# A change to a kernel

A Trainium2 kernel in raw Bass. Each change is traced through the code before it is run; then its result is given, and at the end why.

## The inputs

From the reference program:

~~~python
kernel_name = 'mk_gnn_resnorm_d1_gnn_r8_3a8f78'
_drawn_inputs = setup_inputs
def setup_inputs(seed: int=0):
    np.random.seed(seed)
    _w = jnp.asarray
    def _rec_inputs():
        import jax
        import jax.numpy as jnp
        _gk = jax.random.key(seed)
        x = -8.776e-05 + 1 * jax.random.normal(jax.random.fold_in(_gk, 1), (6250, 256), jnp.float32)
        _s = jax.random.randint(jax.random.fold_in(_gk, 2), (100000,), 0, 6250, jnp.int32)
        _d = jax.random.randint(jax.random.fold_in(_gk, 3), (100000,), 0, 6250, jnp.int32)
        _loop = jnp.arange(6250, dtype=jnp.int32)
        src = jnp.concatenate([_s, _d, _loop])
        dst = jnp.concatenate([_d, _s, _loop])
        _o = jnp.argsort(dst, stable=True)
        src = src[_o]
        dst = dst[_o]
        edge_type_16 = jax.random.randint(jax.random.fold_in(_gk, 12), (206250,), 0, 16, jnp.int32)
        edge_weight1 = jax.random.uniform(jax.random.fold_in(_gk, 13), (206250, 1), jnp.float32, 0.0, 0.999998)
        return (x, src, dst, edge_type_16, edge_weight1)
    x, src, dst, edge_type_16, edge_weight1 = _rec_inputs()
    def _L0_gnn_setup():
        import jax, jax.numpy as jnp
        import numpy as np
        N_NODES = 2500
        N_EDGES = 40000
        NUM_RELS = 16
        IN_FEAT = 256
        OUT_FEAT = 256
        key = jax.random.key(seed)
        k_h, k_w, k_n, k_s, k_d, k_r = jax.random.split(key, 6)
        h = jax.random.normal(k_h, (N_NODES, IN_FEAT), dtype=jnp.float32)
        weight = jax.random.normal(k_w, (NUM_RELS, IN_FEAT, OUT_FEAT), dtype=jnp.float32)
        norm = jax.random.uniform(k_n, (N_EDGES, 1), dtype=jnp.float32)
        src = jax.random.randint(k_s, (N_EDGES,), 0, N_NODES, dtype=jnp.int32)
        dst = jax.random.randint(k_d, (N_EDGES,), 0, N_NODES, dtype=jnp.int32)
        rel_type = jax.random.randint(k_r, (N_EDGES,), 0, NUM_RELS, dtype=jnp.int32)
        return {'h': h, 'weight': weight, 'norm': norm, 'src': src, 'dst': dst, 'rel_type': rel_type}
    _L0_gnn_all = _L0_gnn_setup()
    _L0_gnn_in = {k: v for k, v in _L0_gnn_all.items() if k in ('weight',)}
    del _L0_gnn_all
    return {'x': x, 'src': src, 'dst': dst, 'edge_type_16': edge_type_16, 'edge_weight1': edge_weight1, 'L0_gnn_weight': _L0_gnn_in['weight']}
def setup_inputs(seed=0):
    import zlib
    import numpy as np
    out = dict(_drawn_inputs(seed))
    spreads = {}
    factors = {}
    for name, (base, spread) in spreads.items():
        noise = np.random.default_rng([zlib.crc32(name.encode()), seed]).standard_normal(out[name].shape)
        drawn = base * np.exp(spread * noise) if base else spread * noise
        out[name] = jnp.asarray(drawn.astype(out[name].dtype))
    for name, factor in factors.items():
        out[name] = (out[name] * factor).astype(out[name].dtype)
    return out
~~~

## The kernel

This version passes the check below. Parts that the changes do not touch are left out, as marked.

~~~python
from collections import namedtuple
from contextlib import ExitStack
from itertools import count
from math import ceil, sqrt
import concourse.bass as bass
from concourse import mybir
ALU = mybir.AluOpType
ACT = mybir.ActivationFunctionType
AX_X = mybir.AxisListType.X
F32 = mybir.dt.float32
F32R = mybir.dt.float32r
I32 = mybir.dt.int32
P = 128
EPS = 1e-5
SB = 128
UNIT = 1
SPREAD = 3.9
def windows(nodes, edges):
    degree = edges / nodes
    sigma = sqrt(degree)
    tiles = ceil((degree * SB + SPREAD * sigma * sqrt(SB)) / P)
    spans = []
    for b in range(0, SB, UNIT):
        first = degree * b - SPREAD * sigma * sqrt(b)
        last = degree * (b + UNIT) + SPREAD * sigma * sqrt(b + UNIT)
        spans.append((max(0, int(first // P)), min(tiles - 1, int(last // P))))
    found = []
    for t in range(tiles):
        units = [b for b, (first, last) in enumerate(spans) if first <= t <= last]
        found.append((UNIT * units[0], UNIT * (units[-1] + 1)))
    return found
def part_windows(degree, nodes, tiles):
    sigma = sqrt(degree)
    found = []
    for j in range(tiles):
        hit = [b for b in range(nodes)
               if max(0, degree * b - SPREAD * sigma * sqrt(b)) // P <= j
               <= min(tiles - 1, (degree * (b + 1) + SPREAD * sigma * sqrt(b + 1) + P - 1) // P)]
        if hit:
            found.append((hit[0], hit[-1] + 1))
    return found
Step = namedtuple("Step", "row column first end parts")
def build(nc, x, src, dst, rel, norm, weight, out):
    N, F = x.shape
    E = src.shape[0]
    R = weight.shape[0]
    KH = F // P
    NB = ceil(N / SB)
    LAST = N - (NB - 1) * SB
    WIN = windows(N, E)
    CT = len(WIN)
    CE = CT * P
    GN = 512 // R
    GROUPS = SB // GN
    OPEN = 2
    RING = 11
    PARTS = ceil(N / GN)
    PT = 10
    BT = GROUPS * PT
    PART_EDGES = PT * P
    SHARED = 6
    DEGREE = E / N
    WMAX = max(end - first for first, end in WIN) * R
    FIRST_ENDS = (4, 9, 13, 17, 22, 26, 30, 34)
    SROW = 330
    SROWS = E // SROW
    SP = 125
    SC = SROWS // SP
    PACK = 125
    BOUNDS = PARTS - GROUPS
    HALF = BOUNDS // 2
    FIRST_AT, TOTAL_AT = 16, 212
    PAD_DST = 1 << 19
    assert FIRST_ENDS[-1] == CT - 1 <= BT - 1 and GROUPS % OPEN == 0 and PARTS == GROUPS * NB
    assert SROWS * SROW == E and SP * SC == SROWS and 2 * HALF == BOUNDS <= 192 and E % PACK == 0
    plan = [[Step(t, t, first, end, [(g, max(first, g * GN), min(end, (g + 1) * GN)) for g in range(GROUPS)
                                     if first < (g + 1) * GN and end > g * GN])
             for t, (first, end) in enumerate(WIN)]]
    for b in range(1, NB):
        steps = []
        for s in range(GROUPS):
            part, base = GROUPS * b + s, GN * s
            if part > GROUPS:
                steps.append(Step(PT * s, BT + s, base - SHARED, base, [(part - 1, base - SHARED, base)]))
            for j, (first, end) in enumerate(part_windows(DEGREE, min(GN, N - GN * part), PT)):
                steps.append(Step(PT * s + j, PT * s + j, base + first, base + end,
                                  [(part, base + first, base + end)]))
        plan.append(steps)
    LAST_TILES = len([1 for step in plan[NB - 1] if step.row >= BT - PT and step.column < BT])
    length = [len(steps) for steps in plan] + [BT, BT]
    start_of = [sum(length[:b]) for b in range(NB + 3)]
    flat = [(b, step) for b in range(NB) for step in plan[b]]
    opens, closes, row_done = {}, {}, {}
    for n, (b, step) in enumerate(flat):
        row_done[b, step.row] = n
        for part, _, _ in step.parts:
            opens.setdefault(part, n)
            closes[part] = n
    ends = [n for n, (b, step) in enumerate(flat)
            if (step.row in FIRST_ENDS if b == 0 else step.column >= BT or step.row % PT == 4) or n == len(flat) - 1]
    ends_before = [sum(1 for end in ends if end < n) for n in range(len(flat))]
    EVAC_LAG = 4
    HELPED = [b for b in range(4, NB - 1) if b % 3 == 1]
    HELPED_ROW = BT - PT + 6
    AT_ONCE = 8
    FETCH = (16, 32, 24, 32, 24)
    EASED = [b for b in range(6, NB - 1) if b % 4 == 2]
    EASED_ROW = BT - 2 * PT + 6
    EASE = (12,) * 6 + (8,) * 7
    SLOTS = 3
    CONVERT, TURN, COPY, KEYS = range(4)
    FIRST_PREPARE = (14, 15, 16, 17)
    SECOND_PREPARE = (1, 2, 4, 6)
    PREPARE = (18, 21, 26, 31)
    AHEAD = 2
    SEEK_ROW, SEEK_GATHER, SEEK_EDGE, SEEK_TURN, SEEK_TABLE, SEEK_COUNTS, SEEK_COPY = 2, 8, 10, 9, 11, 12, 13
    WEIGHTS_AT = {12 + n * 23 // R: n for n in range(R)}
    WEIGHTS_BEFORE = 2
    SURE = 8
    CONFIRM = 3
    PRODUCT_FROM = 6
    NORM_AT = 10
    ENDED_AT, TOTAL_STEP, FLAG_AT = 12, 14, 18
    def products_at(b, t):
        if b == NB - 1:
            return 2 if PRODUCT_FROM <= t < PRODUCT_FROM + KH * R // 2 else 0
        def upto(t):
            return 0 if t < PRODUCT_FROM else ceil(KH * R * (t - PRODUCT_FROM + 1) / (length[b] - PRODUCT_FROM))
        return upto(t) - upto(t - 1)
    DIRECT = 4
    ET = 125
    NT = E // ET
    NR = 125
    NN = N // NR
    assert NT * ET == E and NN * NR == N and KH * P == F and ET <= P
    acc = nc.dram_tensor("acc", [N, F], F32, kind="Internal").ap()
    packed = nc.dram_tensor("packed", [4, E + PART_EDGES], I32, kind="Internal").ap()
    norm_i = norm.rearrange("e a -> (e a)").bitcast(I32)
    with ExitStack() as ctx:
        def sb(name, shape, dt=F32):
            return ctx.enter_context(nc.sbuf_tensor(name, shape, dt))
        fast = ExitStack()
        def sbf(name, shape, dt=F32):
            return fast.enter_context(nc.sbuf_tensor(name, shape, dt))
        def sem(name):
            return ctx.enter_context(nc.semaphore(name))
# ... lines 147 to 151 left out
        bound_col = sb("bound_col", [P, 2])
        sample_i = sb("sample_i", [P, SC], I32)
        sample = sb("sample", [P, SC])
        below = sb("below", [P, SC, BOUNDS])
        hit_row = sb("hit_row", [P, 2])
        hit_row_i = sb("hit_row_i", [P, 2], I32)
        hit_cnt = sb("hit_cnt", [P, 2])
        first_edge = sb("first_edge", [P, 2])
        first_i = sb("first_i", [1, BOUNDS], I32)
        tiles_row = sb("tiles_row", [1, BOUNDS])
        tiles_i = sb("tiles_i", [1, BOUNDS], I32)
        tiles_of = sb("tiles_of", [P, BOUNDS])
        ones_row = sb("ones_row", [1, P])
        pad_i = sb("pad_i", [64, 2, PART_EDGES // 64], I32)
        raw = sb("raw", [BT, 4, P], I32)
        raw_f = sb("raw_f", [BT, 3, P])
        meta = sb("meta", [P, SLOTS, 4, BT])
        idx = sb("idx", [P, SLOTS, BT], I32)
        key_a = sb("key_a", [P, BT])
        key_all = sb("key_all", [P, BT])
        key = sb("key", [P, SLOTS, BT + GROUPS])
        key_in = sb("key_in", [P, BT + GROUPS])
        key_hit = sb("key_hit", [P, BT + GROUPS])
        tile_no = sb("tile_no", [P, PT])
        hits = sb("hits", [P, 1])
        total = sb("total", [P, 1])
        first_base = sb("first_base", [P, CT])
        first_width = sb("first_width", [P, CT])
        win_base = sb("win_base", [P, BT + GROUPS])
        win_width = sb("win_width", [P, BT + GROUPS])
        block_base = sb("block_base", [P, NB + 1])
        col_iota = sb("col_iota", [P, WMAX])
        rows = sb("rows", [P, BT, F])
        spread = sb("spread", [P, RING, WMAX])
        xr = sb("xr", [P, F])
        direct_idx = sb("direct_idx", [P, DIRECT], I32)
# ... lines 188 to 194 left out
        flag_i = sb("flag_i", [1, 1], I32)
        w_raw = sb("w_raw", [P, 2, KH, F])
        w_parts = sbf("w_parts", [P, R, KH, 2, F], F32R)
        a_hi = sbf("a_hi", [P, 2, KH, R, SB], F32R)
# ... lines 199 to 211 left out
        g_msgT = sb("g_msgT", [P, KH, P])
        g_mask = sb("g_mask", [P, R])
        g_y = sb("g_y", [P, F])
        g_eq = sb("g_eq", [P, P])
        g_dup = sb("g_dup", [P, P])
        g_ndup = sb("g_ndup", [P, 1])
        g_to = sb("g_to", [P, 1])
        g_toi = sb("g_toi", [P, 1], I32)
        n_stat = sb("n_stat", [P, 6])
        n_mv = sb("n_mv", [P, 2])
        n_std = sb("n_std", [P, 1])
        n_rstd = sb("n_rstd", [P, 1])
        n_out = sb("n_out", [P, F])
        ps_a = ctx.enter_context(nc.psum_tensor("ps_a", [P, OPEN, KH, GN * R], F32))
        ps_m = ctx.enter_context(nc.psum_tensor("ps_m", [P, 512], F32))
        ps_i = ctx.enter_context(nc.psum_tensor("ps_i", [P, 512], F32))
        ps_z = ctx.enter_context(nc.psum_tensor("ps_z", [P, 2, 512], F32))
        spare = rows[:, CT:BT, :].rearrange("p t f -> p (t f)")
        hit_dst = spare[:, 0:2 * SROW].bitcast(I32).rearrange("p (q e) -> p q e", q=2)
        bound_row, first_tile, first_near = (spare[:, n:n + BOUNDS]
                                             for n in range(2 * SROW, 2 * SROW + 3 * BOUNDS, BOUNDS))
        unused = below[:, :, :].rearrange("p c b -> p (c b)")
        near_rows, near_src = unused[:, 0:F], unused[0:1, 2 * F:2 * F + P].bitcast(I32)
        NODE = "an edge's source is a node's number, as the row gathers take it too"
        ease_rows, ease_src = unused[:, F:2 * F], unused[0:1, 2 * F + P:2 * F + 2 * P].bitcast(I32)
        hit_cmp = z_rows.rearrange("p n f -> p (n f)")[:, 0:2 * SROW].rearrange("p (q e) -> p q e", q=2)
        ps_f = ps_m[:, 256:512]
        iota = ps_i[:, 0:WMAX]
        ps_t = ps_m[:, 0:KH * P].rearrange("p (k e) -> p k e", k=KH)
        ps_d = ps_z[:, 1, 0:P]
        ps_r = ps_a[:, :, 0, :]
        ps_s = ps_z[:, 0, 0:F]
        general_weights_in = sem("general_weights_in")
        constants_made = sem("constants_made")
        acc_filled = sem("acc_filled")
        general_started = sem("general_started")
        tile_edges_in = sem("tile_edges_in")
        src_rows_in = sem("src_rows_in")
        dst_rows_in = sem("dst_rows_in")
        messages_turned = sem("messages_turned")
        messages_copied = sem("messages_copied")
        relation_multiplied = sem("relation_multiplied")
        relation_added = sem("relation_added")
# ... lines 255 to 285 left out
        spreads_made = sem("spreads_made")
        tiles_summed = sem("tiles_summed")
        a_upper_made = sem("a_upper_made")
        products_made = sem("products_made")
# ... lines 290 to 317 left out
        G = slice(0, ET)
        def wait(eng, s, b, per, more):
            if b * per + more > 0:
                eng.wait_ge(s, b * per + more)
        def blocks(eng, one):
            for k in range(NB + 2):
                one(k, k < NB, 1 <= k <= NB, 2 <= k)
        def signals(n):
            return ends_before[n] + 1 if n >= 0 else 0
        def prepared(b, t, step):
            if b == 0:
                return [1] if t == FIRST_PREPARE[step] else []
            found = [2] if b == 1 and t == SECOND_PREPARE[step] else []
            if t == PREPARE[step] and 3 <= b + AHEAD < NB:
                found.append(b + AHEAD)
            return found
        evacuated_at = {}
        for part, n in closes.items():
            evacuated_at.setdefault(n, []).append(part)
        def columns(b):
            return CT if b == 0 else BT
        def own_tiles(b):
            return [step.row for step in plan[b] if step.column < BT and not helped(b, step.row) and not eased(b, step.row)]
        def helped(b, row):
            return b in HELPED and row == HELPED_ROW
        def eased(b, row):
            return b in EASED and row == EASED_ROW
        def pair(row):
            return row // PT * (SURE // 2) + row % PT // 2
        def is_late(b, row):
            return row % PT >= SURE or (b == 0 and row == CT - 1)
# ... lines 349 to 355 left out
        def arrives(b, row):
            return late_in[row // PT] if is_late(b, row) else rows_in[pair(row)]
        def arrival(b, row):
            if is_late(b, row):
                return late_in[row // PT], 16 if row == CT - 1 else 32
            return rows_in[pair(row)], upto[b, row]
        def fast_sync(sp):
            def load_edges(b):
                for s in range(GROUPS):
                    n = GROUPS * (b - 1) + s
                    first = sp.value_load(first_i[0:1, n:n + 1], min_val=0, max_val=E)
                    sp.dma_start(raw[PT * s:PT * s + PT, :, :],
                                 packed[:, bass.ds(first, PART_EDGES)].rearrange("a (j p) -> j a p", p=P)).then_inc(
                                     edges_in, 16)
            def open_tile(b):
                if b > HELPED[0]:
                    sp.wait_ge(tiles_summed, signals(row_done[b - 3, HELPED_ROW]))
                n = GROUPS * b - 1
                first = sp.value_load(first_i[0:1, n:n + 1], min_val=0, max_val=E)
                sp.dma_start(near_src[:, :], packed[0:1, bass.ds(first + HELPED_ROW % PT * P, P)]).then_inc(
                    near_src_in, 16)
                sp.wait_ge(near_src_in, 16 * (HELPED.index(b) + 1))
# ... lines 378 to 391 left out
            def raw_left(b):
                sp.wait_ge(edges_converted, b)
                sp.wait_ge(edges_turned, b)
            def load_weights(n):
                if n >= 2:
                    sp.wait_ge(w_lower_made, n - 1)
                sp.dma_start(w_raw[:, n % 2, :, :], weight[n, :, :].rearrange("(k p) n -> p k n", p=P)).then_inc(
                    weights_in[n % 2], 16)
            sp.dma_start(direct_idx[:, :], src[0:DIRECT * P].rearrange("(j p) -> p j", p=P),
                         allow_slow_non_contiguous=True).then_inc(direct_idx_in, 16)
            for a, v in enumerate((src, dst, rel, norm_i)):
                sp.dma_start(raw[0:CT, a, :], v[0:CE].rearrange("(j p) -> j p", p=P)).then_inc(edges_in, 16)
            sp.dma_start(sample_i[0:SP, :], dst.rearrange("(p c e) -> p c e", c=SC, e=SROW)[:, :, 0],
                         allow_slow_non_contiguous=True).then_inc(samples_in, 16)
# ... lines 406 to 417 left out
            load_edges(3)
            for b in range(1, NB):
                if b + 3 < NB:
                    raw_left(b + 3)
                    load_edges(b + 3)
# ... lines 423 to 427 left out
                fetch_rows(b, 1)
            sp.wait_ge(rows_normalised, NB)
            EVEN = LAST // 16 * 16
            sp.dma_start(out[(NB - 1) * SB:N - LAST + EVEN, :], z_out[0:EVEN, :]).then_inc(rows_out, 16)
            sp.dma_start(out[N - LAST + EVEN:N, :], z_out[EVEN:LAST, :]).then_inc(rows_out, 16)
            flag = uncounted(sp)
            sp.wait_ge(rows_out, (NB + 1) * 16)
            return flag
        def fast_pool(pool):
            pool.memset(ident[:, :], 0.0).then_inc(constants_made, 1)
            pool.iota(bound_row[:, :], [[GN, BOUNDS]], base=SB, channel_multiplier=0,
                      allow_small_or_imprecise_dtypes=True).then_inc(constants_made, 1)
            pool.iota(bound_col[:, :], [[GN * HALF, 2]], base=SB, channel_multiplier=GN,
                      allow_small_or_imprecise_dtypes=True).then_inc(constants_made, 1)
            pool.wait_ge(constants_made, 3)
            pool.affine_select(out=ident[:, :], in_=ident[:, :], compare_op=ALU.not_equal, fill=1.0,
                               base=0, pattern=[[-1, P]], channel_multiplier=1).then_inc(constants_made, 1)
            pool.iota(tile_no[:, :], [[1, PT]], base=0, channel_multiplier=0,
                      allow_small_or_imprecise_dtypes=True).then_inc(constants_made, 1)
            pool.memset(pad_i[:, 0, :], 0).then_inc(padding_made, 1)
            pool.memset(pad_i[:, 1, :], PAD_DST).then_inc(padding_made, 1)
            pool.iota(block_base[:, :], [[SB * R, NB + 1]], base=0, channel_multiplier=0,
                      allow_small_or_imprecise_dtypes=True).then_inc(constants_made, 1)
            pool.iota(col_iota[:, :], [[1, WMAX]], base=1, channel_multiplier=0,
                      allow_small_or_imprecise_dtypes=True).then_inc(constants_made, 1)
            for width, t0, t1 in runs([(step.end - step.first) * R for step in plan[0]]):
                pool.memset(first_width[:, t0:t1], float(width)).then_inc(window_widths_made, 1)
            gathered = [pool.alloc_register(f"gathered{s}") for s in range(GROUPS)]
            def gather(b, row, arrived):
                index = direct_idx[:, row:row + 1] if b == 0 and row < DIRECT else idx[:, b % SLOTS, row:row + 1]
                pool.indirect_dma_start(rows[:, row, :], None, x,
                                        bass.IndirectOffsetOnAxis(ap=index, axis=0)).then_inc(arrived, 16)
            def confirm(s):
                pool.wait_ge(late_in[s], gathered[s])
                pool.sem_inc(optional_rows_in, 1)
            def buffers_left(b, row):
                used = [row_done[b - 1, r] for r in range(row, row + 5) if (b - 1, r) in row_done]
                if used:
                    pool.wait_ge(tiles_summed, signals(max(used)))
            def gather_first():
                pool.wait_ge(direct_idx_in, 16)
                for t in range(CT):
                    if t == DIRECT:
                        pool.wait_ge(keys_made, 1)
                    if t == SEEK_GATHER:
                        pool.wait_ge(hit_row_made, 1)
                        for q in range(2):
                            pool.indirect_dma_start(hit_dst[0:HALF, q, :], None, dst.rearrange("(r e) -> r e", e=SROW),
                                                    bass.IndirectOffsetOnAxis(ap=hit_row_i[0:HALF, q:q + 1], axis=0),
                                                    bounds_check=SROWS - 1, oob_is_err=False).then_inc(hit_row_in, 16)
                    gather(0, t, arrives(0, t))
                for s in range(GROUPS):
                    pool.reg_mov(gathered[s], 32 if PT * s + PT <= CT else 16)
            def gather_block(b):
                pool.wait_ge(keys_made, b + 1)
                for row in own_tiles(b):
                    s, j = row // PT, row % PT
                    n = GROUPS * (b - 1) + s
                    if row % 5 == 0:
                        buffers_left(b, row)
                    if j == CONFIRM and n > 0:
                        confirm((s - 1) % GROUPS)
                    if j < SURE:
                        gather(b, row, arrives(b, row))
                    elif j == SURE:
                        tiles = pool.value_load(tiles_i[0:1, n:n + 1], min_val=-BOUNDS * P, max_val=BOUNDS * P)
                        with pool.If(tiles > SURE):
                            gather(b, row, late_in[s])
                            pool.reg_add(gathered[s], gathered[s], 16)
                            with pool.If(tiles > SURE + 1):
                                gather(b, row + 1, late_in[s])
                                pool.reg_add(gathered[s], gathered[s], 16)
            gather_first()
            pool.wait_ge(tile_counts_ready, 1)
            for b in range(1, NB):
                gather_block(b)
        def fast_vector(dve):
            seek_step = count(1)
            key_step = count(1)
            def done(ins):
                ins.then_inc(seek_steps, 1)
                dve.wait_ge(seek_steps, next(seek_step))
            def seek_samples():
                dve.wait_ge(samples_in, 16)
                done(dve.tensor_copy(sample[0:SP, :], sample_i[0:SP, :]))
                for c in range(SC):
                    dve.tensor_scalar(below[0:SP, c, :], bound_row[0:SP, :], sample[0:SP, c:c + 1], None,
                                      ALU.is_gt).then_inc(samples_compared, 1)
            B = slice(0, HALF)
            def seek_row():
                dve.wait_ge(samples_counted, 1)
                done(dve.tensor_scalar(hit_row[B, :], ps_f[B, 0:2], -1.0, 0.0, ALU.add, ALU.max))
                dve.tensor_copy(hit_row_i[B, :], hit_row[B, :]).then_inc(hit_row_made, 1)
            def seek_edge():
                dve.wait_ge(hit_row_in, 32)
                for q in range(2):
                    done(dve.tensor_scalar(hit_cmp[B, q, :], hit_dst[B, q, :], bound_col[B, q:q + 1], None, ALU.is_lt))
                    done(dve.reduce_sum(hit_cnt[B, q:q + 1], hit_cmp[B, q, :], axis=AX_X))
                dve.scalar_tensor_tensor(out=first_edge[B, :], in0=hit_row[B, :], scalar=float(SROW),
                                         in1=hit_cnt[B, :], op0=ALU.mult, op1=ALU.add).then_inc(first_edge_made, 1)
            def seek_table():
                dve.wait_ge(first_edge_turned, 2)
                done(dve.tensor_scalar(first_near[0:1, :], ps_f[0:1, FIRST_AT:FIRST_AT + BOUNDS], 1.0 / P,
                                       (1.0 - P) / (2 * P), ALU.mult, ALU.add))
                done(dve.tensor_scalar(first_tile[0:1, :], first_near[0:1, :], float(1 << 23), None, ALU.add))
                done(dve.tensor_scalar(first_near[0:1, :], first_tile[0:1, :], float(-(1 << 23)), None, ALU.add))
                dve.tensor_scalar(first_i[0:1, :], first_near[0:1, :], float(P), None, ALU.mult).then_inc(
                    first_edges_ready, 1)
                done(dve.tensor_tensor(tiles_row[0:1, 0:BOUNDS - 1], first_near[0:1, 1:BOUNDS],
                                       first_near[0:1, 0:BOUNDS - 1], ALU.subtract))
                done(dve.memset(tiles_row[0:1, BOUNDS - 1:BOUNDS], float(LAST_TILES)))
                dve.sem_inc(tile_counts_made, 1)
                dve.tensor_copy(tiles_i[0:1, :], tiles_row[0:1, :]).then_inc(tile_counts_ready, 1)
            def seek_copy():
                later = sorted({step.column: step for step in plan[2]}.items())
                for column, step in later:
                    dve.memset(win_base[:, column:column + 1], float(step.first * R - 1)).then_inc(window_bases_made, 1)
                    dve.memset(win_width[:, column:column + 1], float((step.end - step.first) * R)).then_inc(
                        window_bases_made, 1)
                dve.wait_ge(window_bases_made, len(first_runs) + 3 + 2 * len(later))
                dve.wait_ge(tile_counts_spread, 1)
                dve.tensor_copy(tiles_of[:, :], ps_f[:, FIRST_AT:FIRST_AT + BOUNDS]).then_inc(tile_counts_copied, 1)
            def key_done(ins):
                ins.then_inc(key_steps, 1)
                dve.wait_ge(key_steps, next(key_step))
            def count_keys(upto, width, k):
                key_done(dve.tensor_tensor(key_in[:, 0:upto], key[:, k, 0:upto], width[:, :], ALU.is_le))
                key_done(dve.scalar_tensor_tensor(out=key_hit[:, 0:upto], in0=key[:, k, 0:upto], scalar=1.0,
                                                  in1=key_in[:, 0:upto], op0=ALU.is_ge, op1=ALU.mult))
                key_done(dve.reduce_sum(hits[:, :], key_hit[:, 0:upto], axis=AX_X))
                dve.tensor_tensor(total[:, :], total[:, :], hits[:, :], ALU.add).then_inc(blocks_counted, 1)
            def first_keys():
                dve.wait_ge(edges_copied, 1)
                m = meta[:, 0, :, 0:CT]
                dve.tensor_copy(idx[:, 0, 0:CT], m[:, 0, :]).then_inc(keys_made, 1)
                key_done(dve.scalar_tensor_tensor(out=key_a[:, 0:CT], in0=m[:, 1, :], scalar=float(R), in1=m[:, 2, :],
                                                  op0=ALU.mult, op1=ALU.add))
                key_done(dve.scalar_tensor_tensor(out=key[:, 0, 0:CT], in0=key_a[:, 0:CT], scalar=block_base[:, 0:1],
                                                  in1=first_base[:, :], op0=ALU.subtract, op1=ALU.subtract))
                count_keys(CT, first_width, 0)
            def keys(b):
# ... lines 569 to 584 left out
                for s in range(GROUPS):
                    n = GROUPS * (b - 1) + s
                    key_done(dve.scalar_tensor_tensor(out=key[:, k, PT * s:PT * s + PT], in0=tile_no[:, :],
                                                      scalar=tiles_of[:, n:n + 1], in1=key_all[:, PT * s:PT * s + PT],
                                                      op0=ALU.is_lt, op1=ALU.mult))
                count_keys(BT + GROUPS, win_width, k)
            def normalise(b):
                wait(dve, products_made, b, 1, -1)
                wait(dve, own_rows_in, b, 16, -16)
                dve.tensor_tensor(z_own[:, :], xr[:, :], ps_z[:, b % 2, 0:F], ALU.add).then_inc(upper_added, 1)
                wait(dve, upper_added, b, 1, -1)
                dve.tensor_tensor(z[:, :], z_own[:, :], ps_z[:, b % 2, F:2 * F], ALU.add).then_inc(residual_added, 1)
                wait(dve, residual_added, b, 1, -1)
                dve.bn_stats(z_stat[:, :], z[:, :]).then_inc(variance_steps, 1)
                wait(dve, variance_steps, b, 2, -3)
                dve.bn_aggr(z_mv[:, :], z_stat[:, :]).then_inc(variance_steps, 1)
                wait(dve, deviation_made, b, 1, -1)
                dve.reciprocal(z_rstd[:, :], z_std[:, :]).then_inc(rstd_made, 1)
                wait(dve, rstd_made, b, 1, -1)
                wait(dve, rows_out, b, 16, -32)
                dve.tensor_scalar(z_out[:, :], z[:, :], z_mv[:, 0:1], z_rstd[:, :],
                                  ALU.subtract, ALU.mult).then_inc(rows_normalised, 1)
            def lower_part(part):
                b, g = part // GROUPS, part % GROUPS
                for h in range(KH):
                    dve.wait_ge(a_upper_made, KH * part + h + 1)
                    nodes = min(GN, N - GN * part)
                    at_g = slice(g * GN, g * GN + nodes)
                    dve.tensor_tensor(a_lo[:, b % 2, h, :, at_g],
                                      ps_a[:, g % OPEN, h, 0:nodes * R].rearrange("p (n r) -> p r n", r=R),
                                      a_hi[:, b % 2, h, :, at_g].bitcast(F32), ALU.subtract).then_inc(
                                          a_lower_made, 1)
            def tile_block(b, sums, products, rows_):
                for t in range(length[b]):
                    n = start_of[b] + t
                    if b == NB - 2 and t == ENDED_AT:
                        dve.wait_ge(blocks_counted, NB)
                        dve.sem_inc(count_ended, 1)
                    if b == NB - 2 and t == FLAG_AT:
                        dve.wait_ge(flag_steps, 1)
                        dve.tensor_scalar(flag_f[:, :], ps_f[0:1, TOTAL_AT:TOTAL_AT + 1], float(E), None,
                                          ALU.not_equal).then_inc(flag_steps, 1)
                        dve.wait_ge(flag_steps, 2)
                        dve.tensor_copy(flag_i[:, :], flag_f[:, :]).then_inc(flag_steps, 1)
                    if sums:
                        if b == 0 and t in WEIGHTS_AT:
                            w = WEIGHTS_AT[t]
                            dve.wait_ge(w_upper_made, w + 1)
                            dve.tensor_tensor(w_parts[:, w, :, 1, :], w_raw[:, w % 2, :, :],
                                              w_parts[:, w, :, 0, :].bitcast(F32), ALU.subtract).then_inc(w_lower_made, 1)
                        for ahead in prepared(b, t, KEYS):
                            keys(ahead)
                        if b == 0 and t in seek:
                            seek[t]()
                        step = plan[b][t]
                        width = (step.end - step.first) * R
                        if n >= RING:
                            dve.wait_ge(tiles_summed, signals(n - RING))
                        dve.tensor_scalar(spread[:, n % RING, 0:width], iota[:, 0:width],
                                          key[:, b % SLOTS, step.column:step.column + 1],
                                          meta[:, b % SLOTS, 3, step.row:step.row + 1],
                                          ALU.is_equal, ALU.mult).then_inc(spreads_made, 1)
                    for part in evacuated_at.get(n - EVAC_LAG - 1, ()):
                        lower_part(part)
                    if rows_ and t == NORM_AT:
                        normalise(b)
            first_runs = runs([step.first * R for step in plan[0]])
            for base, t0, t1 in first_runs:
                dve.memset(first_base[:, t0:t1], float(base - 1)).then_inc(window_bases_made, 1)
            dve.memset(spare[:, 2 * SROW + BOUNDS:], 0.0).then_inc(window_bases_made, 1)
            dve.memset(total[:, :], 0.0).then_inc(window_bases_made, 1)
            dve.memset(ones_row[:, :], 1.0).then_inc(window_bases_made, 1)
            dve.memset(ones[:, :], 1.0).then_inc(columns_made, 1)
            dve.memset(eps_col[:, :], EPS).then_inc(columns_made, 1)
            dve.wait_ge(window_bases_made, len(first_runs) + 3)
            dve.wait_ge(window_widths_made, len(runs([step.end - step.first for step in plan[0]])))
            dve.wait_ge(constants_made, 6)
            dve.tensor_copy(iota, col_iota[:, :]).then_inc(columns_made, 1)
            first_keys()
            dve.wait_ge(columns_made, 3)
            seek_samples()
            seek = {SEEK_ROW: seek_row, SEEK_EDGE: seek_edge, SEEK_TABLE: seek_table, SEEK_COPY: seek_copy}
            blocks(dve, tile_block)
        def runs(values):
            starts = [n for n, v in enumerate(values) if n == 0 or v != values[n - 1]]
            return [(values[n], n, m) for n, m in zip(starts, starts[1:] + [len(values)])]
        def fast_scalar(act):
            def convert_edges(b):
                wait(act, edges_in, b, 64, 64)
                wait(act, edges_turned, b, 1, 0)
                C = columns(b)
                act.activation(raw_f[0:C, :, :], raw[0:C, 0:3, :], ACT.Copy).then_inc(edges_converted, 1)
            def copy_edges(b):
                k, C = b % SLOTS, columns(b)
                wait(act, edges_turned, b, 1, 1)
                if b >= SLOTS:
                    act.wait_ge(spreads_made, start_of[b - SLOTS + 1])
                act.activation(meta[:, k, :, 0:C], ps_m[:, 0:4 * C].rearrange("p (a t) -> p a t", a=4),
                               ACT.Copy).then_inc(edges_copied, 1)
            def pack_edges():
                for a, v in enumerate((src, dst, rel, norm_i)):
                    act.dma_start(packed[a, 0:E].rearrange("(p e) -> p e", p=PACK),
                                  v.rearrange("(p e) -> p e", p=PACK)).then_inc(edges_packed, 16)
                act.wait_ge(padding_made, 2)
                for a in range(4):
                    act.dma_start(packed[a, E:E + PART_EDGES].rearrange("(p e) -> p e", p=64),
                                  pad_i[:, int(a == 1), :]).then_inc(edges_packed, 16)
            def evacuate(part):
                b, g = part // GROUPS, part % GROUPS
                act.wait_ge(tiles_summed, signals(closes[part]))
                if g == 0:
                    wait(act, products_made, b, 1, -1)
                nodes = min(GN, N - GN * part)
                for h in range(KH):
                    act.activation(a_hi[:, b % 2, h, :, g * GN:g * GN + nodes],
                                   ps_a[:, g % OPEN, h, 0:nodes * R].rearrange("p (n r) -> p r n", r=R),
                                   ACT.Copy).then_inc(a_upper_made, 1)
            def open_tile(b):
                if b > EASED[0]:
                    act.wait_ge(tiles_summed, signals(row_done[b - 4, EASED_ROW]))
                n = GROUPS * b - 2
                first = act.value_load(first_i[0:1, n:n + 1], min_val=0, max_val=E)
                act.dma_start(ease_src[:, :], packed[0:1, bass.ds(first + EASED_ROW % PT * P, P)]).then_inc(
                    ease_src_in, 16)
            def fetch_rows(part):
# ... lines 710 to 726 left out
            def tile_block(b, sums, products, rows_):
                for t in range(length[b]):
                    if sums:
                        if b == 0 and t in WEIGHTS_AT:
                            n = WEIGHTS_AT[t]
                            act.wait_ge(weights_in[n % 2], 16 * (n // 2 + 1))
                            act.activation(w_parts[:, n, :, 0, :], w_raw[:, n % 2, :, :], ACT.Copy).then_inc(
                                w_upper_made, 1)
                        for ahead in prepared(b, t, CONVERT):
# ... lines 736 to 751 left out
        def fast_tensor(pe):
            def seek_count():
                pe.wait_ge(columns_made, 2)
                pe.wait_ge(edges_copied, 1)
                pe.wait_ge(samples_compared, SC)
                for q in range(2):
                    for c in range(SC):
                        ins = pe.matmul(ps_f[0:HALF, q:q + 1], below[0:SP, c, q * HALF:(q + 1) * HALF],
                                        ones[0:SP, :], start=c == 0, stop=c == SC - 1)
                ins.then_inc(samples_counted, 1)
            def seek_turn():
                pe.wait_ge(first_edge_made, 1)
                for q in range(2):
                    at_q = FIRST_AT + q * HALF
                    pe.transpose(ps_f[0:1, at_q:at_q + HALF], first_edge[0:HALF, q:q + 1],
                                 ident[0:HALF, 0:HALF]).then_inc(first_edge_turned, 1)
            def seek_counts():
                pe.wait_ge(tile_counts_made, 1)
                pe.matmul(ps_f[:, FIRST_AT:FIRST_AT + BOUNDS], ones_row[0:1, :], tiles_row[0:1, :],
                          start=True, stop=True).then_inc(tile_counts_spread, 1)
            def turn_edges(b):
                wait(pe, edges_converted, b, 1, 1)
                wait(pe, edges_copied, b, 1, 0)
                if b == 1:
                    pe.wait_ge(tile_counts_copied, 1)
                C = columns(b)
                for a in range(4):
                    v = raw_f[0:C, a, :] if a < 3 else raw[0:C, a, :].bitcast(F32)
                    ins = pe.transpose(ps_m[:, a * C:(a + 1) * C], v, ident[0:C, 0:C])
                ins.then_inc(edges_turned, 1)
# ... lines 782 to 795 left out
            def tile_block(b, sums, products, rows_):
                done, arrived = 0, set()
                for t in range(length[b]):
                    if sums:
                        n, step = start_of[b] + t, plan[b][t]
                        if b == NB - 2 and t == TOTAL_STEP:
                            pe.wait_ge(count_ended, 1)
                            pe.matmul(ps_f[0:1, TOTAL_AT:TOTAL_AT + 1], total[:, :], ones[:, :], start=True,
                                      stop=True).then_inc(flag_steps, 1)
                        for ahead in prepared(b, t, TURN):
                            turn_edges(ahead)
                        if b == 0 and t == SEEK_TURN:
                            seek_turn()
                        if b == 0 and t == SEEK_COUNTS:
                            seek_counts()
                        pe.wait_ge(spreads_made, n + 1)
                        if step.row not in arrived:
                            arrived.add(step.row)
                            if helped(b, step.row):
                                h = HELPED.index(b)
                                pe.wait_ge(near_rows_in[h % 2], 16 * P * (h // 2 + 1))
                            elif eased(b, step.row):
                                h = EASED.index(b)
                                pe.wait_ge(ease_rows_in[h % 2], 16 * P * (h // 2 + 1))
                            elif b == 0 or step.row % PT < SURE:
                                if arrival(b, step.row) not in arrived:
                                    arrived.add(arrival(b, step.row))
                                    pe.wait_ge(*arrival(b, step.row))
                            elif step.row % PT == SURE:
                                pe.wait_ge(optional_rows_in, GROUPS * (b - 1) + step.row // PT + 1)
                        gathered = rows[:, step.row, :]
                        if helped(b, step.row):
                            gathered = near_rows
                        elif eased(b, step.row):
                            gathered = ease_rows
                        for h in range(KH):
                            for part, begin, stop in step.parts:
                                if opens[part] == n and part >= OPEN:
                                    pe.wait_ge(a_lower_made, KH * (part - OPEN) + h + 1)
                            for part, begin, stop in step.parts:
                                g, zero = part % GROUPS, (part % GROUPS) * GN
                                if begin < 0:
                                    zero -= SB
                                ins = pe.matmul(
                                    ps_a[:, g % OPEN, h, (begin - zero) * R:(stop - zero) * R],
                                    gathered[:, h * P:(h + 1) * P],
                                    spread[:, n % RING, (begin - step.first) * R:(stop - step.first) * R],
                                    start=opens[part] == n, stop=False, skip_group_check=True)
                        if n in ends:
                            ins.then_inc(tiles_summed, 1)
                    if products:
                        for _ in range(products_at(b, t)):
                            product(b, done)
                            done += 1
            pe.wait_ge(constants_made, 4)
            turn_edges(0)
            seek_count()
            blocks(pe, tile_block)
        def uncounted(eng):
            eng.wait_ge(flag_steps, 3)
            return eng.value_load(flag_i[0:1, 0:1], min_val=0, max_val=1)
        def general_sync(sp):
            sp.dma_start(acc, x).then_inc(acc_filled, 16)
            sp.dma_start(w_sb[:, :, :, :], weight.rearrange("r (k p) n -> p r k n", p=P)).then_inc(
                general_weights_in, 16)
            sp.wait_ge(general_started, 1)
            sp.wait_ge(acc_filled, 16)
            with sp.Fori(0, NT) as i:
# ... lines 864 to 878 left out
        def general_pool(pool):
            pool.memset(earlier[:, :], 1.0).then_inc(constants_made, 1)
            pool.iota(rel_iota[:, :], [[1, R]], base=0, channel_multiplier=0,
                      allow_small_or_imprecise_dtypes=True).then_inc(constants_made, 1)
            pool.wait_ge(constants_made, 8)
# ... lines 884 to 902 left out
        def general_vector(dve):
# ... lines 904 to 906 left out
                def done(ins):
                    ins.then_inc(general_steps, 1)
# ... lines 909 to 941 left out
            L = slice(0, NR)
# ... lines 943 to 958 left out
        def general_scalar(act):
            with act.Fori(0, NT) as i:
                act.wait_ge(messages_turned, i * 3 + 2)
                act.activation(g_msgT[:, :, 0:ET], ps_t[:, :, 0:ET], ACT.Copy).then_inc(messages_copied, 1)
            with act.Fori(0, NN) as t:
                act.wait_ge(norm_variance_made, t + 1)
                act.activation(n_std[0:NR, :], n_mv[0:NR, 1:2], ACT.Sqrt, bias=eps_col[0:NR, :]).then_inc(
                    norm_deviation_made, 1)
# ... lines 967 to 985 left out
        def _(sp):
            flag = fast_sync(sp)
            with sp.If(flag == 1):
                general_sync(sp)
        @block.gpsimd
        def _(pool):
            fast_pool(pool)
            with pool.If(uncounted(pool) == 1):
                general_pool(pool)
        @block.vector
        def _(dve):
            fast_vector(dve)
            with dve.If(uncounted(dve) == 1):
                general_vector(dve)
        @block.scalar
        def _(act):
            fast_scalar(act)
            with act.If(uncounted(act) == 1):
                general_scalar(act)
        @block.tensor
        def _(pe):
            fast_tensor(pe)
            with pe.If(uncounted(pe) == 1):
                general_tensor(pe)
_INS = ["x", "src", "dst", "edge_type_16", "edge_weight1", "L0_gnn_weight"]
def kernel(**inputs):
# ... lines 1012 to 1016 left out
    for name in _INS:
        a = np.ascontiguousarray(inputs[name])
        arrays[f"in_{name}"] = a
        args.append(nc.dram_tensor(f"in_{name}", a.shape, mybir.dt.from_np(a.dtype), kind="ExternalInput").ap())
    out = nc.dram_tensor("out", inputs["x"].shape, F32, kind="ExternalOutput").ap()
# ... lines 1022 to 1024 left out
~~~

## The check

Each version is built for the chip and then run in the instruction-level simulator with its race detector on. The run must end, and the outputs must be finite and agree with the reference within bounds. A version can fail by a data race, a semaphore race, a deadlock, NaN or inf, wrong values, a read of memory that it has not written, or a refusal by the build. The simulator fills memory that was never written with NaN and refuses most reads of bytes that still belong to an earlier tile.

## Change 1, to the kernel above

~~~diff
--- before.py
+++ after.py
@@ -54,6 +54,7 @@
     GROUPS = SB // GN
     OPEN = 2
     RING = 11
+    WIDE_FROM, WIDE = 2, 14
     PARTS = ceil(N / GN)
     PT = 10
     BT = GROUPS * PT
@@ -61,7 +62,6 @@
     SHARED = 6
     DEGREE = E / N
     WMAX = max(end - first for first, end in WIN) * R
-    FIRST_ENDS = (4, 9, 13, 17, 22, 26, 30, 34)
     SROW = 330
     SROWS = E // SROW
     SP = 125
@@ -71,7 +71,7 @@
     HALF = BOUNDS // 2
     FIRST_AT, TOTAL_AT = 16, 212
     PAD_DST = 1 << 19
-    assert FIRST_ENDS[-1] == CT - 1 <= BT - 1 and GROUPS % OPEN == 0 and PARTS == GROUPS * NB
+    assert CT <= BT and GROUPS % OPEN == 0 and PARTS == GROUPS * NB
     assert SROWS * SROW == E and SP * SC == SROWS and 2 * HALF == BOUNDS <= 192 and E % PACK == 0
     plan = [[Step(t, t, first, end, [(g, max(first, g * GN), min(end, (g + 1) * GN)) for g in range(GROUPS)
                                      if first < (g + 1) * GN and end > g * GN])
@@ -96,9 +96,15 @@
         for part, _, _ in step.parts:
             opens.setdefault(part, n)
             closes[part] = n
-    ends = [n for n, (b, step) in enumerate(flat)
-            if (step.row in FIRST_ENDS if b == 0 else step.column >= BT or step.row % PT == 4) or n == len(flat) - 1]
+    ends = list(range(len(flat)))
     ends_before = [sum(1 for end in ends if end < n) for n in range(len(flat))]
+    slot_of, last_user, user = [], [], {}
+    for n in range(len(flat)):
+        later = n - start_of[WIDE_FROM]
+        slot_of.append(n % RING if later < 0 else
+                       (start_of[WIDE_FROM] + later % WIDE) % RING if later % WIDE < RING else later % WIDE)
+        last_user.append(user.get(slot_of[n], -1))
+        user[slot_of[n]] = n
     EVAC_LAG = 4
     HELPED = [b for b in range(4, NB - 1) if b % 3 == 1]
     HELPED_ROW = BT - PT + 6
@@ -107,6 +113,7 @@
     EASED = [b for b in range(6, NB - 1) if b % 4 == 2]
     EASED_ROW = BT - 2 * PT + 6
     EASE = (12,) * 6 + (8,) * 7
+    LOWER_LAG = 9
     SLOTS = 3
     CONVERT, TURN, COPY, KEYS = range(4)
     FIRST_PREPARE = (14, 15, 16, 17)
@@ -118,7 +125,7 @@
     WEIGHTS_BEFORE = 2
     SURE = 8
     CONFIRM = 3
-    PRODUCT_FROM = 6
+    PRODUCT_FROM = 8
     NORM_AT = 10
     ENDED_AT, TOTAL_STEP, FLAG_AT = 12, 14, 18
     def products_at(b, t):
@@ -230,7 +237,15 @@
         hit_dst = spare[:, 0:2 * SROW].bitcast(I32).rearrange("p (q e) -> p q e", q=2)
         bound_row, first_tile, first_near = (spare[:, n:n + BOUNDS]
                                              for n in range(2 * SROW, 2 * SROW + 3 * BOUNDS, BOUNDS))
-        unused = below[:, :, :].rearrange("p c b -> p (c b)")
+        over_below = below.rearrange("p c b -> p (c b)")
+        fit = SC * BOUNDS // WMAX
+        assert WIDE - RING <= fit
+        def spread_at(n):
+            later = slot_of[n] - RING
+            if later < 0:
+                return spread[:, slot_of[n], :]
+            return over_below[:, later * WMAX:later * WMAX + WMAX]
+        unused = w_raw.rearrange("p a k n -> p (a k n)")
         near_rows, near_src = unused[:, 0:F], unused[0:1, 2 * F:2 * F + P].bitcast(I32)
         NODE = "an edge's source is a node's number, as the row gathers take it too"
         ease_rows, ease_src = unused[:, F:2 * F], unused[0:1, 2 * F + P:2 * F + 2 * P].bitcast(I32)
@@ -460,8 +475,8 @@
             def confirm(s):
                 pool.wait_ge(late_in[s], gathered[s])
                 pool.sem_inc(optional_rows_in, 1)
-            def buffers_left(b, row):
-                used = [row_done[b - 1, r] for r in range(row, row + 5) if (b - 1, r) in row_done]
+            def buffer_left(b, row):
+                used = [row_done[b - 1, r] for r in ([row, row + 1] if row % PT == SURE or helped(b - 1, row) or eased(b - 1, row) else [row]) if (b - 1, r) in row_done]
                 if used:
                     pool.wait_ge(tiles_summed, signals(max(used)))
             def gather_first():
@@ -483,8 +498,8 @@
                 for row in own_tiles(b):
                     s, j = row // PT, row % PT
                     n = GROUPS * (b - 1) + s
-                    if row % 5 == 0:
-                        buffers_left(b, row)
+                    if j <= SURE:
+                        buffer_left(b, row)
                     if j == CONFIRM and n > 0:
                         confirm((s - 1) % GROUPS)
                     if j < SURE:
@@ -638,13 +653,13 @@
                             seek[t]()
                         step = plan[b][t]
                         width = (step.end - step.first) * R
-                        if n >= RING:
-                            dve.wait_ge(tiles_summed, signals(n - RING))
-                        dve.tensor_scalar(spread[:, n % RING, 0:width], iota[:, 0:width],
+                        if last_user[n] >= 0:
+                            dve.wait_ge(tiles_summed, signals(last_user[n]))
+                        dve.tensor_scalar(spread_at(n)[:, 0:width], iota[:, 0:width],
                                           key[:, b % SLOTS, step.column:step.column + 1],
                                           meta[:, b % SLOTS, 3, step.row:step.row + 1],
                                           ALU.is_equal, ALU.mult).then_inc(spreads_made, 1)
-                    for part in evacuated_at.get(n - EVAC_LAG - 1, ()):
+                    for part in evacuated_at.get(n - LOWER_LAG, ()):
                         lower_part(part)
                     if rows_ and t == NORM_AT:
                         normalise(b)
@@ -839,7 +854,7 @@
                                 ins = pe.matmul(
                                     ps_a[:, g % OPEN, h, (begin - zero) * R:(stop - zero) * R],
                                     gathered[:, h * P:(h + 1) * P],
-                                    spread[:, n % RING, (begin - step.first) * R:(stop - step.first) * R],
+                                    spread_at(n)[:, (begin - step.first) * R:(stop - step.first) * R],
                                     start=opens[part] == n, stop=False, skip_group_check=True)
                         if n in ends:
                             ins.then_inc(tiles_summed, 1)
~~~

### Trace

1. The hunks, in order.
   - `WIDE_FROM, WIDE = 2, 14` are new and `FIRST_ENDS` goes. The assert becomes `CT <= BT`.
   - `ends` becomes every step, so `tiles_summed` counts one per step. `slot_of` and `last_user` are new.
   - `LOWER_LAG = 9` replaces `EVAC_LAG + 1` = 5 for `lower_part`. `PRODUCT_FROM` goes from 6 to 8.
   - Slots 11 to 13 of the spread ring lie over `below`. `near_rows`, `near_src`, `ease_rows` and `ease_src` move from `below` to `w_raw`.
   - Pool's `buffer_left` waits row by row, no longer by fives.
   - The DVE write and the PE read both use `spread_at(n)`.

2. Sizes. N=6250, E=206250, degree 33, R=16, NB=49, GN=32, PARTS=196, BT=40. CT = ceil((4224+253.5)/128) = 35, so `CT <= BT` holds. `below` is [P,5,192], 960 floats.
   Does `assert WIDE - RING <= fit` hold? The widest windows of `windows`: at t=30, node 109 enters (33·110+235=3865 ≥ 3840) and the end is 128, width 19. At t=29: 105 to 124, 19. At t=28: 101 to 120, 19. At t=27: 98 to 116, 18. WMAX = 304 and fit = 960//304 = 3, against 3 needed. The part windows reach about 15 nodes (j=6: 16 to 31), so every width fits in 304.

3. Slots. Block 0 has 35 steps and block 1 has 40+3 = 43, so `start_of[2]` = 78; later full blocks have 44. For n=78 to 88, `later % 14` is 0 to 10 and the slot is (78+l)%11 = 1 to 10, then 0. For n=89, 90, 91 the slots are 11, 12, 13. That makes fourteen distinct slots per turn.
   `last_user` gives n-11 for n=78 and n-14 from n=92. `if last_user[n] >= 0: dve.wait_ge(tiles_summed, signals(last_user[n]))` orders the write behind the matmuls of that user, since `signals(n)` is now n+1.

4. Slots 11 to 13 have `last_user` -1 at first use. Can DVE overwrite `below` at n=89 while PE still reads it? Step 88 waits for `signals(77)` = 78 from PE, and PE runs `seek_count()` before `blocks(pe, tile_block)`. `seek_row` also waits `samples_counted`. The readers are finished, and the first PE read of slot 11 waits `spreads_made` 90.

5. `near_*` and `ease_*` in `w_raw`: [P,2,2,256] is 1024 floats. `near_rows` is 0:256, `ease_rows` 256:512, `near_src` 512:640, `ease_src` 640:768, all disjoint.
   Can they hit a live weight? The last weight, n=15, sits at t = 12+345//16 = 33 of block 0, where DVE reads `w_raw` after ACT's `w_upper_made`. HELPED starts at block 4 and EASED at 6. `near_src` needs SP to have gone on to later blocks: `raw_left(4)` wants `edges_turned` 4, which PE gives in block 1 at t=21, after `spreads_made` 55, and DVE signals those behind the weight work. The exact call of `open_tile` is left out; even at `raw_left(3)` PE is past step 36 (block 1, t=2). The reuse waits name `row_done[b - 3, HELPED_ROW]` and `row_done[b - 4, EASED_ROW]`, exact under the new `signals`.

6. `lower_part` now runs at DVE step closes+9. PE opens part p+2 only with `a_lower_made` of part p. Is there a cycle in block 0?
   - Part 0 closes at (1056+126.7)//128 = 9 and part 2 opens at 1932.8//128 = 15. PE stops at 15 until DVE does step 18, three steps further on. Spread 18 needs `signals(7)` = 8, met. DVE step 17 runs `keys(1)`, which needs ACT's copy, which needs `turn_edges(1)` at PE t=15. In the PE loop `for ahead in prepared(b, t, TURN)` stands before the matmuls and their `a_lower_made` wait, so the turn is issued first. It waits for `tile_counts_copied`, DVE step 13. No cycle through the printed lines.
   - Part 1 closes at 17 and lowers at 26; part 3 opens at 23. Spread 26 needs `signals(15)` = 16, met. The weight at t=26 is n=10, which wants `w_lower_made` 9, given by w=8 at t=23.
   - Part 2 closes at 26 and lowers at 35, where part 4 opens; spread 35 needs 25. Part 3 closes at 34 and lowers at 43; part 5 opens at 46.

7. A middle block: shared steps stand at t=0, 11, 22, 33 and close the preceding parts. Lowers fall at 9, 20, 31, 42; the next-but-one parts open at 12, 23, 34 and t=1 of the next block. DVE can reach each lower with its ring.
   `normalise` at t=10 waits for ACT's deviation; the lower at 9 is ahead of it as the one at 5 was. KEYS at t=31 needs the PE turn at 21 and the ACT copy at 26; PE needs the lower at 31 only at step 34. PE's total at t=14 needs nothing of DVE beyond 9, so the DVE flag at 18 is reachable.

8. Products begin at t=8 while the last lower of the preceding block comes at DVE t=9. Is that read ordered? `product` is left out. The old order could follow from `spreads_made` alone in middle blocks, but in block NB `sums` is false and no spread is waited for, so the passing version needs an explicit wait inside `product` there. DVE step 9 does not depend on PE beyond step 8, so such a wait is met. Counts: upto reaches ceil(32·36/36) = 32 in 44 steps, 32 in the 40 steps of block NB, and 2·16 = 32 over t=8 to 23 of block NB-1. Lowering part 195 falls at t=8 of block NB.

9. Row buffers. A gather of (b,row) waits for `row_done[b-1,row]`, which for row PT·s is the later own step. j=8 waits for rows 8 and 9, covering the optional gather of 9. In block 1, rows 35 to 39 have no earlier user and alias `spare`. Row 34 has already made Pool wait for 35 signals, which follow DVE's seeks.

10. Two rows share `rows_in[pair(row)]`. Can gather (b+1, even) feed the wait of (b, odd)? The `arrived` set treats the pair's arrival as one and PE waits at the even row for it. When the even row is helped (36) or eased (26), PE first waits at the odd row; the new `[row, row + 1]` clause on `helped(b - 1, row) or eased(b - 1, row)` makes Pool wait for 37 or 27 as well. `upto` is left out, but this matches its use. Late rows are confirmed by Pool itself; `confirm` at j=3 needs only row 3 of the preceding block, so PE at row 38 is not starved.

11. PSUM: PE's start on a bank of `ps_a` still waits for `a_lower_made`, which follows `a_upper_made`. The Trainium skill's PSUM page calls for ordering by bank and quadrant, and these waits cover whole banks. Operands stay fp32 SBUF slices at 4-byte starts, and no allocation grows.

12. Weighing. No printed line leaves an access unordered or closes a cycle. The riskiest new access is the product's read of `a_lo` at t=8 against the lower at t=9, closed only by a wait inside a left-out function that block NB requires. Next is PE step 15 against DVE step 18, closed by the turn being issued before the matmuls. The forecast is a pass.

Verdict before the run: it passes the check (chance of passing: 83 in 100).

### Result

The version passed the check. It also gave the right result on a Trainium2 chip.

## Why change 1 passed

A near version failed with a semaphore race:

~~~text
SemaphoreRace: Pool (I-17933) increments semaphore 181:rows_in15 from 112 to 128 and is not ordered after PE (I-48124)'s wait for it >= 112, which can be met by Pool (I-17696) (incremented it to 112) and also by this update: on hardware the wait may pass after either.
~~~

From that version to this one:

~~~diff
--- before.py
+++ after.py
@@ -477,5 +477,5 @@
                 pool.sem_inc(optional_rows_in, 1)
             def buffer_left(b, row):
-                used = [row_done[b - 1, r] for r in ([row, row + 1] if row % PT == SURE else [row]) if (b - 1, r) in row_done]
+                used = [row_done[b - 1, r] for r in ([row, row + 1] if row % PT == SURE or helped(b - 1, row) or eased(b - 1, row) else [row]) if (b - 1, r) in row_done]
                 if used:
                     pool.wait_ge(tiles_summed, signals(max(used)))
~~~

The easiest break is in Pool's `buffer_left`. Two rows share one arrival semaphore through `pair(row)`, and PE normally waits for the pair at its even row. In a helped block Pool does not gather row 36. PE waits `near_rows_in` there and reaches `rows_in[15]` only at row 37.

The near version let the next block's gather of row 36 go once PE had finished row 36, so its increment could arrive before PE's wait at row 37. The message fits. `rows_in15` is pair 3·4+3, rows 36 and 37. It gains 32 in each of blocks 1, 2 and 3 (96), then 16 in helped block 4 (112). Block 5's row 36 takes it to 128. Blocks and rows are recounted from the code; the message names only instructions and values.

The clause `helped(b - 1, row) or eased(b - 1, row)` makes Pool wait for `row_done` of rows 36 and 37, which lies after PE's wait. The eased pair, rows 26 and 27, has the same shape; its failure is not run. The earlier kernel waited for the latest of rows 35 to 39 in `buffers_left`. The rule is that an increment able to meet a wait, but not counted by it, must be ordered after that wait or after the increments that the wait counted.

The trace in hindsight. The forecast was right. Step 10 decided it: PE waits at the odd row when the even one is helped or eased, and Pool then waits for 37 or 27. Step 12 ranked other places as riskiest and did not name this one.

Step 5 is one short in a count: "after `spreads_made` 55". Block 1, t=21 is n=56, so the turn follows step 55, whose wait is `spreads_made` 56; the conclusion stands.

Step 7 is false where it says that PE's total at t=14 needs nothing of DVE beyond 9. That matmul waits for `count_ended`, which DVE gives at t=12 (`ENDED_AT`), and PE has by then waited for the spread of t=13. Both come before DVE's wait for `flag_steps` at t=18, so the conclusion stands.

Step 8 inferred a wait inside left-out `product`, step 5 rested on the unseen call of `open_tile`, and step 10 on unseen `upto`. The simulator's pass shows no race or deadlock there under its checker, and the chip run gave right values.

To carry over. When a coarse buffer wait is split into per-row waits, check for each semaphore shared by several rows that the next increment follows the consumer's actual wait or the increments which that wait counts, including blocks where one of those rows is fetched by another path.
